# A change to a kernel

A Trainium2 kernel in raw Bass. Each change is traced through the code before it is run; then its result is given, and at the end why.

## The inputs

From the reference program:

~~~python
kernel_name = 'mk_flamingo_gated_d1_seqx_r4_59e8da'
~~~

The reference program's inputs, by name, type and shape:

~~~text
x: float32 [4, 512, 512]
fside_BxS2xS2_0: float32 [4, 512, 512]
ctx_1024: float32 [4, 512, 256]
g_xattn: float32 [1]
g_ffn: float32 [1]
L0_ffn_gate_w: float32 [16, 512]
L0_ffn_w_gate: float32 [16, 512, 352]
L0_ffn_w_up: float32 [16, 512, 352]
L0_ffn_w_down: float32 [16, 352, 512]
L0_ffn_ws_gate: float32 [512, 704]
L0_ffn_ws_up: float32 [512, 704]
L0_ffn_ws_down: float32 [704, 512]
~~~

## The kernel

This version passes the check below. Parts that the changes do not touch are left out, as marked.

~~~python
from contextlib import ExitStack
import concourse.bass as bass
from concourse import mybir
ALU = mybir.AluOpType
ACT = mybir.ActivationFunctionType
AX = mybir.AxisListType
F32 = mybir.dt.float32
R32 = mybir.dt.float32r
BF16 = mybir.dt.bfloat16
U32 = mybir.dt.uint32
P = 128
BANK = 512
LN_EPS = 1e-5
Q_EPS = 1e-6
QMAX = 127.0
MAGIC = 12582912.0
EXP_MIN = -87.33654
def flamingo_block(nc, x, guw, dw, g_x, g_f, gate_w, w_gate, w_up, w_down, s_gate, s_up, s_down, out):
    B, T, D = x.shape
    I2 = dw.shape[2]
    E, _, I = w_gate.shape
# ... lines 22 to 24 left out
    J = T // P
    C = D // P
    C2 = I2 // P
# ... lines 28 to 35 left out
    assert T == BANK and D == BANK and 2 * SREST == P and 2 * I2 == D and HALF == 2 and M == 3 and E % 2 == 0
# ... lines 37 to 44 left out
    x2n_dram = nc.dram_tensor("x2n_scratch", (B * T, D), F32).ap()
    eo_dram = nc.dram_tensor("expert_out_scratch", (E * CAP, D), F32).ap()
# ... lines 47 to 49 left out
    def place(cursor, name, shape, dt=F32):
        n = 2 if dt == BF16 else 4
        for k in shape[1:]:
            n *= k
        at = cursor[0]
        cursor[0] += -(-n // 32) * 32
        return nc.alloc_sbuf_tensor_at(name, shape, dt, offset=at)
    cur = [base]
    x2 = place(cur, "x2", [P, B, J, D])
    ident = place(cur, "ident", [P, P])
    ident_b = place(cur, "ident_b", [P, P], BF16)
    ones = place(cur, "ones", [P, P])
    before = place(cur, "before", [P, P])
# ... lines 63 to 70 stand in the diff
    gate_hi = place(cur, "gate_hi", [P, C, E], R32)
    gate_lo = place(cur, "gate_lo", [P, C, E], R32)
    wts = place(cur, "wts", [P, 2, NT])
    slots = place(cur, "slots", [P, 2, NT], U32)
# ... lines 75 to 78 left out
    w1 = place(cur, "w1", [P, J, D])
    xn = place(cur, "xn", [P, J, D])
    xr = place(cur, "xr", [P, J, D], BF16)
    wr = place(cur, "wr", [P, J, D], BF16)
    q_x = place(cur, "q_x", [P, C, T], BF16)
    q_w = place(cur, "q_w", [P, C, D], BF16)
    diag_a = place(cur, "diag_a", [P, D])
    row_s_a = place(cur, "row_s_a", [P, D])
    row_w_a = place(cur, "row_w_a", [P, D])
    y = place(cur, "y", [P, J, D])
    route = cur[0]
    w2 = place(cur, "w2", [P, J, I2])
    gated = place(cur, "gated", [P, J, I2])
    ar = place(cur, "ar", [P, J, I2], BF16)
    wr2 = place(cur, "wr2", [P, J, I2], BF16)
# ... lines 94 to 103 stand in the diff
    shared = cur[0]
    xt_hi = place(cur, "xt_hi", [P, C, T], R32)
    xt_lo = place(cur, "xt_lo", [P, C, T], R32)
    sgu_at = cur[0]
# ... lines 108 to 110 left out
    sd_lo = place(cur, "sd_lo", [P, MS, D], R32)
    sd_hi = place(cur, "sd_hi", [P, MS, D], R32)
# ... lines 113 to 116 left out
    raw_sd = place([sd_at], "raw_sd", [P, MS, D])
    cur = [route]
# ... lines 119 to 125 left out
    r_seq = place(cur, "r_seq", [P, 2, B, E])
# ... lines 127 to 129 left out
    cur = [region]
    raw_gu, raw_d, w_hi, w_lo, wd_hi, wd_lo, ex_xhi, ex_xlo, eo, xg = ([None, None] for _ in range(10))
    raw_gu[0] = place(cur, "raw_gu0", [P, 2, C, I])
    raw_d[0] = place(cur, "raw_d0", [P, M, D])
    w_hi[0] = place(cur, "w_hi0", [P, 2, C, I], R32)
    w_lo[0] = place(cur, "w_lo0", [P, 2, C, I], R32)
    xg[0] = place(cur, "xg0", [P, HALF, D])
    assert cur[0] <= route
    cur = [route]
    xg[1] = place(cur, "xg1", [P, HALF, D])
    wd_hi[0] = place(cur, "wd_hi0", [P, M, D], R32)
    wd_lo[0] = place(cur, "wd_lo0", [P, M, D], R32)
    assert cur[0] <= shared
    cur = [shared]
    raw_gu[1] = place(cur, "raw_gu1", [P, 2, C, I])
    raw_d[1] = place(cur, "raw_d1", [P, M, D])
    w_hi[1] = place(cur, "w_hi1", [P, 2, C, I], R32)
    w_lo[1] = place(cur, "w_lo1", [P, 2, C, I], R32)
    wd_hi[1] = place(cur, "wd_hi1", [P, M, D], R32)
    wd_lo[1] = place(cur, "wd_lo1", [P, M, D], R32)
# ... lines 150 to 152 left out
    cur = [sd_at]
    ex_xhi[1] = place(cur, "ex_xhi1", [P, C, CAP], R32)
    ex_xlo[1] = place(cur, "ex_xlo1", [P, C, CAP], R32)
    for q in range(2):
        eo[q] = place(cur, f"eo{q}", [P, HALF, D])
    ex_hhi = place(cur, "ex_hhi", [P, M, CAP], R32)
    ex_hlo = place(cur, "ex_hlo", [P, M, CAP], R32)
    ex_silu = place(cur, "ex_silu", [P, 2, CAP])
    ex_hid = place(cur, "ex_hid", [P, 2, CAP])
    cur = [region]
# ... lines 163 to 169 stand in the diff
            return ctx.enter_context(nc.semaphore(name))
        ps_a = ctx.enter_context(nc.psum_tensor("ps_a", [P, 2, BANK], F32))
        ps_gu = ctx.enter_context(nc.psum_tensor("ps_gu", [P, 2, BANK], F32))
        ps_d = ctx.enter_context(nc.psum_tensor("ps_d", [P, 4, BANK], F32))
        ps_xt = ps_a[:, :, :].rearrange("p u (c n) -> p (u c) n", n=CAP)
        x0_in, x_in, w1_in, w2_in, gates_in, router_in = (sem(n) for n in ("x0_in", "x_in", "w1_in", "w2_in", "gates_in", "router_in"))
        sgu_in, sd_in = sem("sgu_in"), sem("sd_in")
        x2n_out = sem("x2n_out")
        const_ready, masks_ready, tanh_done = sem("const_ready"), sem("masks_ready"), sem("tanh_done")
        router_t, router_hi, router_lo = sem("router_t"), sem("router_hi"), sem("router_lo")
        sgu_hi, sgu_lo, sdn_hi, sdn_lo = sem("sgu_hi"), sem("sgu_lo"), sem("sdn_hi"), sem("sdn_lo")
        full, free = [sem("full_a"), sem("full_b")], [sem("free_a"), sem("free_b")]
# ... lines 182 to 195 stand in the diff
            sem("pos_done"), sem("table_mm"), sem("idx_ready"), sem("routed"))
        raw_in = [sem("raw_in0"), sem("raw_in1")]
        xg_in = [sem("xg_in0"), sem("xg_in1")]
        eo_out = [sem("eo_out0"), sem("eo_out1")]
        col_done, ex_xt, ex_xh, ex_x = sem("col_done"), sem("ex_xt"), sem("ex_xh"), sem("ex_x")
        ex_whi, ex_wlo, ex_wdhi, ex_wdlo = sem("ex_whi"), sem("ex_wlo"), sem("ex_wdhi"), sem("ex_wdlo")
        ex_gu, ex_sg, ex_h, ex_hi, ex_lo, ex_d, ex_eo = (
            sem(n) for n in ("ex_gu", "ex_sg", "ex_h", "ex_hi", "ex_lo", "ex_d", "ex_eo"))
        cols_staged = sem("cols_staged")
        slot_cols, got_in, sum_half, summed, out_done = (
            sem("slot_cols"), [[sem(f"got_in{k}_{half}") for half in "ab"] for k in range(2)], sem("sum_half"), sem("summed"), sem("out_done"))
        block = ctx.enter_context(nc.Block())
        LA, LB = 0, 1
        COUNT = (A_UNITS, B_UNITS)
        SPARE = ((ps_d[:, 0, :], ps_d[:, 1, :], ps_d[:, 2, :]), (ps_d[:, 3, :], ps_gu[:, 0, :], ps_gu[:, 1, :]))
        def bank(layer, n=0, wide=False):
            return SPARE[layer][n - 1] if wide and n else ps_a[:, layer, :]
        def unit(layer, b, u):
            return COUNT[layer] * b + u + 1
        @block.sync
        def _(sp):
            def load_w1(b):
                sp.dma_start(w1[:], guw_v[b]).then_inc(w1_in, 16)
            def load_w2(b):
                sp.dma_start(w2[:], dw_v[b]).then_inc(w2_in, 16)
# ... lines 221 to 226 left out
            def store_x2n(b):
                sp.wait_ge(x2n_done, b + 1)
# ... lines 229 to 232 left out
            sp.dma_start(x2[:, 0], x_v[0]).then_inc(x0_in, 16)
            load_w1(0)
            sp.dma_start(y[0:E, 0, :], gate_w).then_inc(router_in, 16)
            sp.dma_start(tg[:, 0:1], g_x.rearrange("(a n) -> a n", a=1).broadcast_to((P, 1))).then_inc(gates_in, 16)
            sp.dma_start(tg[:, 1:2], g_f.rearrange("(a n) -> a n", a=1).broadcast_to((P, 1))).then_inc(gates_in, 16)
            load_w2(0)
            sp.dma_start(x2[:, 1:B], x_v[1:B].rearrange("b p j d -> p b j d")).then_inc(x_in, 16)
            whole, rest = slice(0, MFULL * P), slice(MFULL * P, IS)
            for n, (src, part, at) in enumerate(((sg_v, whole, 0), (su_v, whole, MFULL * P),
                                                 (sg_v, rest, 2 * MFULL * P), (su_v, rest, 2 * MFULL * P + SREST))):
                width = part.stop - part.start
                sp.dma_start(raw_sgu[:, :, at:at + width], src[:, :, part]).then_inc(sgu_in, 16)
# ... lines 245 to 247 left out
            sp.wait_ge(qw_done[LA], 1)
            load_w1(1)
            with sp.Fori(1, B - 1) as r:
                sp.wait_ge(qw_done[LB], r)
                load_w2(r)
                sp.wait_ge(qw_done[LA], r + 1)
                load_w1(r + 1)
                store_x2n(r - 1)
            sp.wait_ge(qw_done[LB], B - 1)
            load_w2(B - 1)
            store_x2n(B - 2)
            sp.wait_ge(gated_done, B)
            load_raw(0, 0)
            store_x2n(B - 1)
            sp.wait_ge(sh_gu, MS * B)
            load_raw(1, 1)
            def step(e, q):
# ... lines 265 to 269 left out
            step(0, 0)
            with sp.Fori(0, E // 2 - 2) as r:
                step(2 * r + 1, 1)
                store_eo(2 * r, 0)
                step(2 * r + 2, 0)
                store_eo(2 * r + 1, 1)
            step(E - 3, 1)
# ... lines 277 to 280 left out
            with sp.Fori(0, B) as b:
                for half in range(2):
                    j = slice(half * J // 2, (half + 1) * J // 2)
                    sp.wait_ge(summed, 2 * b + half + 1)
                    sp.dma_start(out_v[b][:, j], x2[:, b, j]).then_inc(out_done, 16)
            sp.wait_ge(out_done, 16 * 2 * B)
        @block.gpsimd
        def _(pool):
            pool.memset(ident[:], 0.0).then_inc(const_ready, 1)
            pool.memset(ones[:], 1.0).then_inc(const_ready, 1)
# ... lines 291 to 296 stand in the diff
                      allow_small_or_imprecise_dtypes=True).then_inc(const_ready, 1)
# ... lines 298 to 323 stand in the diff
                pool.wait_ge(sgu_hi, 1)
                pool.tensor_tensor(sw_lo[:, c0:c1, :], raw_sgu[:, c0:c1, :], sw_hi[:, c0:c1, :].bitcast(F32),
                                   ALU.subtract).then_inc(sgu_lo, 1)
            def split_shared_down():
                pool.wait_ge(sdn_hi, 1)
                pool.tensor_tensor(sd_lo[:, 0:MFULL, :], raw_sd[:, 0:MFULL, :], sd_hi[:, 0:MFULL, :].bitcast(F32),
                                   ALU.subtract)
# ... lines 331 to 349 stand in the diff
            with pool.Fori(2, B) as r:
                iteration(r, r - 1)
            iteration(None, B - 1)
            def gather(e, q):
                pool.tensor_copy(idx_col[:, q, :], idx[:, :, e]).then_inc(col_done, 1)
                pool.wait_ge(col_done, e + 1)
                pool.sem_inc(cols_staged, 1)
# ... lines 357 to 359 left out
            pool.wait_ge(x2n_out, 16 * B)
            pool.wait_ge(free[LB], unit(LB, B - 1, B_LGT))
# ... lines 362 to 365 left out
            def step(e, q):
                pool.wait_ge(ex_xt, e + 1)
                gather(e + 2, q)
            step(0, 0)
            with pool.Fori(0, E // 2 - 2) as r:
                step(2 * r + 1, 1)
                step(2 * r + 2, 0)
            step(E - 3, 1)
            pool.wait_ge(eo_out[0], 16 * (E // 2))
            pool.wait_ge(eo_out[1], 16 * (E // 2))
            def gather_rows(b, k):
# ... lines 377 to 379 left out
                pool.sem_inc(cols_staged, 1)
# ... lines 381 to 387 left out
            with pool.Fori(1, B // 2) as r:
# ... lines 389 to 392 left out
        def _(act):
            act.wait_ge(gates_in, 32)
            act.activation(tg[:], tg[:], ACT.Tanh).then_inc(tanh_done, 1)
            def split_shared():
                act.wait_ge(sgu_in, 64)
                act.activation(sw_hi[:], raw_sgu[:], ACT.Copy).then_inc(sgu_hi, 1)
            def split_shared_down():
                act.wait_ge(sd_in, 32)
                act.activation(sd_hi[:, 0:MFULL, :], raw_sd[:, 0:MFULL, :], ACT.Copy)
                act.activation(sd_hi[0:SREST, MFULL, :], raw_sd[0:SREST, MFULL, :], ACT.Copy).then_inc(sdn_hi, 1)
            def copy_row(layer, b, u, dst, scale=1.0):
                act.wait_ge(full[layer], unit(layer, b, u))
                act.activation(dst[:], bank(layer), ACT.Copy, scale=scale).then_inc(free[layer], 1)
            def quantise(b, src, inv, dst, steps, scaled, done):
                act.wait_ge(steps, b + 1)
                for j in range(J):
                    last = act.activation(src[:, j, :], src[:, j, :], ACT.Copy, bias=MAGIC, scale=inv[:, j:j + 1])
                last.then_inc(scaled, 1)
                rounded(b, src, dst, scaled, done)
            def rounded(b, src, dst, scaled, done):
                act.wait_ge(scaled, b + 1)
                act.activation(dst[:], src[:], ACT.Copy, bias=-MAGIC).then_inc(done, 1)
            def integers(layer, b, u0, u, dst, wide=False, n0=0):
                act.wait_ge(full[layer], unit(layer, b, u0 + u))
# ... lines 417 to 422 stand in the diff
            def x_hi(b, wide):
                for c in range(C):
                    act.wait_ge(full[LB], unit(LB, b, B_X2T + c))
                    act.activation(xt_hi[:, c, :], bank(LB, c, wide), ACT.Copy).then_inc(xt_hi_done, 1)
            def logits(b):
                act.wait_ge(full[LB], unit(LB, b, B_LG))
                act.activation(diag_b[0:E, :], bank(LB)[0:E, :], ACT.Copy).then_inc(free[LB], 1)
            def token_logits(b):
                act.wait_ge(full[LB], unit(LB, b, B_LGT))
                act.activation(lg[:].rearrange("p (b j) e -> p b (j e)", j=J)[:, b], bank(LB)[:, 0:J * E],
                               ACT.Copy).then_inc(free[LB], 1)
            def sh(f, m):
# ... lines 435 to 437 left out
                if m == MFULL:
                    act.wait_ge(sh_lo, n)
                    act.activation(sh_hid[0:SREST, 1 - m % 2, :], ps_gu[SREST:P, 0, :], ACT.Copy)
                act.activation(sh_hid[0:k, m % 2, :], ps_gu[0:k, 0, :], ACT.Silu).then_inc(sh_sg, 1)
                act.wait_ge(sh_h, n + 1)
                act.wait_ge(sh_ring, n + 1)
                act.activation(sh_hhi[0:k, m % RING, :], sh_hid[0:k, m % 2, :], ACT.Copy).then_inc(sh_hi, 1)
            def iteration(a, b, f):
# ... lines 446 to 455 stand in the diff
                    copy_row(LA, a, A_S, row_s_a)
                if b is not None:
                    integers(LB, b, B_QA, 0, q_a)
                    quantise(b, w2, small[LB]["w_inv"], wr2, w_steps[LB], w_scaled[LB], qw_done[LB])
                    copy_row(LB, b, B_WSTEP, row_w_b, scale=tg[:, 0:1])
                    integers(LB, b, B_QW, 0, q_w2)
                sh_chunk(3)
                if a is not None:
# ... lines 464 to 470 stand in the diff
                    integers(LA, a, A_QW, 0, q_w, f is None, 2)
                    integers(LA, a, A_QW, 1, q_w, f is None, 2)
                sh_chunk(5)
# ... lines 474 to 482 left out
            act.wait_ge(router_t, 1)
            act.activation(gate_hi[:], ps_gu[:, 0, 0:C * E].rearrange("p (c e) -> p c e", c=C),
                           ACT.Copy).then_inc(router_hi, 1)
# ... lines 486 to 492 stand in the diff
                act.wait_ge(raw_in[q], 64 * k + 64)
                act.activation(w_hi[q][:], raw_gu[q][:], ACT.Copy).then_inc(ex_whi, 1)
            def weights_d(e, q):
                act.activation(wd_hi[q][:, 0:M - 1, :], raw_d[q][:, 0:M - 1, :], ACT.Copy)
                act.activation(wd_hi[q][0:ROWS[M - 1], M - 1, :], raw_d[q][0:ROWS[M - 1], M - 1, :],
                               ACT.Copy).then_inc(ex_wdhi, 1)
            def tokens(e, q):
                act.wait_ge(ex_xt, e + 1)
                act.activation(ex_xhi[q][:], ps_xt, ACT.Copy).then_inc(ex_xh, 1)
            def hidden(e, q, m, first):
                n, k = M * e + m, ROWS[m]
                if first and m == 0:
                    act.wait_ge(sh_sum, B)
# ... lines 506 to 510 left out
                act.activation(ex_hhi[0:k, m, :], ex_hid[0:k, (q + m) % 2, :], ACT.Copy).then_inc(ex_hi, 1)
            def rows_out(e, k, q):
# ... lines 513 to 515 left out
                act.activation(eo[q][:], ps_d[:, 2 * q:2 * q + 2, :], ACT.Copy).then_inc(ex_eo, 1)
            def step(e, k, q, first=False, last=False, evict=True):
# ... lines 518 to 530 left out
            for m in range(MS):
                sh(B - 1, m)
# ... lines 533 to 537 left out
            step(0, 0, 0, first=True)
            step(1, 0, 1, evict=False)
            step(2, 1, 0, evict=False)
            with act.Fori(1, E // 2 - 1) as r:
                step(2 * r + 1, r, 1)
                step(2 * r + 2, r + 1, 0)
            step(E - 1, E // 2 - 1, 1, last=True)
            rows_out(E - 1, E // 2 - 1, 1)
        @block.vector
        def _(dve):
            links = [0, 0]
            LINKS = (LINKS_A, LINKS_B)
            def link(ins, layer, b):
                links[layer] += 1
                ins.then_inc(chain[layer], 1)
# ... lines 553 to 572 stand in the diff
                                  ALU.max).then_inc(free[layer], 1)
            def ratio(layer, b, u, w_max, x_max):
                sm, width = small[layer], w_max.shape[1]
                w = sm["recip_w"][:, 0:width]
                dve.wait_ge(free[layer], unit(layer, b, u))
                link(dve.tensor_scalar(w, w_max, Q_EPS, None, ALU.max), layer, b)
# ... lines 579 to 603 stand in the diff
                dve.wait_ge(full[LA], unit(LA, a, A_RS))
                dve.tensor_tensor(xn[:], xn[:], bank(LA, 1, wide).unsqueeze(1).broadcast_to((P, J, D)),
                                  ALU.mult).then_inc(free[LA], 1)
# ... lines 607 to 620 stand in the diff
                                         scalar=small[layer]["x_step"][:, j:j + 1], in1=row[:],
                                         op0=ALU.mult, op1=ALU.mult).then_inc(free[layer], 1)
            def sh(f, m):
                n = MS * f + m
# ... lines 625 to 627 left out
                dve.tensor_tensor(sh_hid[0:k, m % 2, :], sh_hid[0:k, m % 2, :], up, ALU.mult).then_inc(sh_h, 1)
                dve.wait_ge(sh_hi, n + 1)
                dve.tensor_tensor(sh_hlo[0:k, m % RING, :], sh_hid[0:k, m % 2, :],
                                  sh_hhi[0:k, m % RING, :].bitcast(F32), ALU.subtract).then_inc(sh_lo, 1)
            def sh_add(f):
                dve.wait_ge(sh_ring, RING + MS * f + MS)
                for j in range(J):
                    last = dve.scalar_tensor_tensor(out=x2[:, f, j, :], in0=ps_d[:, j, :], scalar=tg[:, 1:2],
                                                    in1=x2[:, f, j, :], op0=ALU.mult, op1=ALU.add)
                last.then_inc(sh_sum, 1)
            def iteration(a, b, f):
                links[:] = [0, 0]
                def sh_chunk(m):
                    if f is not None:
                        sh(f, m)
# ... lines 643 to 663 stand in the diff
                sh_chunk(1)
                if b is not None:
                    second_activations(b)
                if a is not None:
# ... lines 668 to 676 stand in the diff
                sh_chunk(3)
                if b is not None:
                    if not (isinstance(b, int) and b == 0):
                        dve.wait_ge(x2n_out, 16 * b)
# ... lines 681 to 695 stand in the diff
                if b is not None:
                    dve.wait_ge(free[LB], unit(LB, b, B_Y + J - 1))
                    link(dve.tensor_tensor(x2[:, b], x2[:, b], y[:], ALU.add), LB, b)
# ... lines 699 to 710 stand in the diff
                sh_chunk(5)
                for c in range(C):
                    if a is not None and c > 0:
                        dequantise(LA, a, A_H, c, row_w_a, xn, f is None)
                    if b is not None:
                        dve.wait_ge(xt_hi_done, C * b + c + 1)
                        dve.tensor_tensor(xt_lo[:, c, :], bank(LB, c, f is None), xt_hi[:, c, :].bitcast(F32),
                                          ALU.subtract).then_inc(free[LB], 1)
                if a is not None:
                    dve.wait_ge(silu_done, a + 1)
                    dve.tensor_tensor(gated[:], gated[:], xn[:, :, I2:D], ALU.mult).then_inc(gated_done, 1)
                if f is not None:
                    sh_add(f)
                assert links[LA] in (0, LINKS_A) and links[LB] in (0, LINKS_B), links
            iteration(0, None, None)
            dve.wait_ge(router_hi, 1)
            dve.tensor_tensor(gate_lo[:], ps_gu[:, 0, 0:C * E].rearrange("p (c e) -> p c e", c=C),
                              gate_hi[:].bitcast(F32), ALU.subtract).then_inc(router_lo, 1)
            iteration(1, 0, None)
            with dve.Fori(2, B) as r:
                iteration(r, r - 1, r - 2)
            iteration(None, B - 1, B - 2)
# ... lines 733 to 737 left out
            def per_tile(ap):
                return ap.unsqueeze(2).broadcast_to((P, NT, E))
            last_f = B - 1
            rev = rev_e[:].unsqueeze(1).broadcast_to((P, NT, E))
# ... lines 742 to 744 left out
            dve.wait_ge(free[LB], unit(LB, B - 1, B_LGT))
# ... lines 746 to 763 left out
            for b in range(1, B):
                last = dve.tensor_tensor(r_seq[:, 1, b, :], r_seq[:, 1, b - 1, :], r_seq[:, 0, b - 1, :], ALU.add)
                then(last) if b < B - 1 else last.then_inc(seq_done, 1)
# ... lines 767 to 808 left out
            def weights_gu(e, q, g):
                if g == 0:
                    dve.wait_ge(ex_whi, e + 1)
                dve.tensor_tensor(w_lo[q][:, g], raw_gu[q][:, g], w_hi[q][:, g].bitcast(F32),
                                  ALU.subtract).then_inc(ex_wlo, 1)
            def weights_d(e, q):
# ... lines 815 to 818 left out
                dve.tensor_tensor(wd_lo[q][0:k, M - 1, :], raw_d[q][0:k, M - 1, :], wd_hi[q][0:k, M - 1, :].bitcast(F32),
                                  ALU.subtract).then_inc(ex_wdlo, 1)
            def tokens(e, q):
                dve.wait_ge(ex_xh, e + 1)
                dve.tensor_tensor(ex_xlo[q][:], ps_xt, ex_xhi[q][:].bitcast(F32), ALU.subtract).then_inc(ex_x, 1)
            def hidden(e, q, m):
                n, k = M * e + m, ROWS[m]
                dve.wait_ge(ex_sg, n + 1)
                dve.tensor_tensor(ex_hid[0:k, (q + m) % 2, :], ex_silu[0:k, (q + m) % 2, :],
                                  ps_gu[0:k, (q + m) % 2, CAP:2 * CAP], ALU.mult).then_inc(ex_h, 1)
                dve.wait_ge(ex_hi, n + 1)
                dve.tensor_tensor(ex_hlo[0:k, m, :], ex_hid[0:k, (q + m) % 2, :], ex_hhi[0:k, m, :].bitcast(F32),
                                  ALU.subtract).then_inc(ex_lo, 1)
            def step(e, q, last=False):
# ... lines 833 to 842 left out
            dve.wait_ge(x2n_out, 16 * B)
# ... lines 844 to 853 left out
            def add_rows(b, r, k, half):
# ... lines 855 to 862 left out
                for j in tiles:
                    last = dve.scalar_tensor_tensor(out=x2_b[:, j, :], in0=got[:, k, j, 1, :], scalar=w_b[:, 1, j:j + 1],
                                                    in1=x2_b[:, j, :], op0=ALU.mult, op1=ALU.add)
                last.then_inc(summed, 1)
            with dve.Fori(0, B // 2) as r:
# ... lines 868 to 871 left out
        def _(pe):
            def three(dst, a_hi, a_lo, b_hi, b_lo, start, stop):
                pe.matmul(dst, a_hi, b_hi, start=start, stop=False)
                pe.matmul(dst, a_hi, b_lo, start=False, stop=False)
                return pe.matmul(dst, a_lo, b_hi, start=False, stop=stop)
            pe.wait_ge(masks_ready, 3)
            def empty(layer, b, u, spare=False):
                if spare:
                    return
                if u > 0 or not (isinstance(b, int) and b == 0):
                    pe.wait_ge(free[layer], unit(layer, b, u) - 1)
            def turned_maxima(layer, b, u, sem_, src):
                pe.wait_ge(sem_, b + 1)
                empty(layer, b, u)
                for c in range(C):
                    last = pe.transpose(bank(layer)[:, c * P:(c + 1) * P], src[:, c * P:(c + 1) * P], ident[:])
                last.then_inc(full[layer], 1)
            def turned_integers(layer, b, u0, c0, sem_, src, n=0, wide=False):
                pe.wait_ge(sem_, b + 1)
                out16 = bank(layer, n, wide).bitcast(BF16)
                for c in (c0, c0 + 1):
                    if c % 2 == 0:
                        empty(layer, b, u0 + c // 2, wide and n > 0)
                    for j in range(J):
                        at = (c % 2 * J + j) * P
# ... lines 897 to 906 stand in the diff
                    last = pe.matmul(bank(layer, j, wide), qx[:, c, j * P:(j + 1) * P], qw[:, c, :], start=(c == 0), stop=(c == n - 1))
                last.then_inc(full[layer], 1)
            def sh_up(f, m, halves=(0, 1)):
                n = MS * f + m
                if halves[0] == 0:
                    if m == 0:
                        pe.wait_ge(free[LB], unit(LB, f, B_X2T + C - 1))
# ... lines 914 to 934 left out
            def iteration(a, b, f):
# ... lines 936 to 944 left out
                def second_product(j):
                    if b is not None:
                        integer_product(LB, b, B_Y, j, C2, q_a, q_w2, f is None)
                def turned_tokens(c):
                    if b is not None:
                        empty(LB, b, B_X2T + c, f is None and c > 0)
                        for j in range(J):
                            last = pe.transpose(bank(LB, c, f is None)[:, j * P:(j + 1) * P], y[:, j, c * P:(c + 1) * P], ident[:])
                        last.then_inc(full[LB], 1)
                up(0, (0,))
                if b is not None:
                    turned_maxima(LB, b, B_T, pm_done[LB], row_w_b)
# ... lines 957 to 963 stand in the diff
                if a is not None:
                    turned_maxima(LA, a, A_XT, pmx_done, diag_a)
                up(2)
                down(1, (0, 1))
# ... lines 968 to 979 stand in the diff
                up(3, (1,))
                second_product(0)
                down(2, (0, 1))
                up(4, (0,))
# ... lines 984 to 990 stand in the diff
                down(2, (2, 3))
                second_product(3)
                if a is not None:
                    turned_integers(LA, a, A_QX, 2, qx_done[LA], xr, 1, f is None)
                down(3, (0, 1))
                if a is not None:
                    turned_integers(LA, a, A_QW, 0, qw_done[LA], wr, 2, f is None)
                down(3, (2, 3))
                if a is not None:
                    turned_integers(LA, a, A_QW, 2, qw_done[LA], wr, 3, f is None)
# ... lines 1001 to 1003 left out
                if b is not None:
                    pe.wait_ge(x2n_done, b + 1)
# ... lines 1006 to 1016 left out
                if b is not None:
                    empty(LB, b, B_LG)
                    if isinstance(b, int) and b == 0:
# ... lines 1020 to 1023 left out
                    last.then_inc(full[LB], 1)
                    empty(LB, b, B_LGT)
                    pe.sem_inc(logits_staged, 1)
                    for j in range(J):
                        last = pe.transpose(bank(LB)[:, j * E:(j + 1) * E], diag_b[0:E, j * P:(j + 1) * P], ident[0:E, 0:E])
                    last.then_inc(full[LB], 1)
            pe.sem_inc(sh_ring, RING)
# ... lines 1031 to 1091 left out
            def down(e, q, m, evicted=True):
                n, k = M * e + m, ROWS[m]
                pe.wait_ge(ex_lo, n + 1)
                if m == 0:
                    pe.wait_ge(ex_wdlo, e + 1)
                    if not evicted:
                        pe.wait_ge(sh_sum, B)
# ... lines 1099 to 1105 left out
            def step(e, k, q, first=False, last=False, evicted=True):
# ... lines 1107 to 1143 left out
~~~

## The check

Each version is built for the chip and then run in the instruction-level simulator with its race detector on. The run must end, and the outputs must be finite and agree with the reference within bounds. A version can fail by a data race, a semaphore race, a deadlock, NaN or inf, wrong values, a read of memory that it has not written, or a refusal by the build. The simulator fills memory that was never written with NaN and refuses most reads of bytes that still belong to an earlier tile.

## Change 1, to the kernel above

~~~diff
--- before.py
+++ after.py
@@ -63,8 +63,9 @@
     slot_no = place(cur, "slot_no", [P, CAP])
     rev_e = place(cur, "rev_e", [P, E])
     tok_parts = place(cur, "tok_parts", [P, 3, NT])
-    powers = place(cur, "powers", [P, 2, J])
-    ln_eps = place(cur, "ln_eps", [P, J])
+    powers = place(cur, "powers", [P, 2, B * J])
+    ln_eps = place(cur, "ln_eps", [P, B * J])
+    zeros = place(cur, "zeros", [P, B * J])
     after_wait = place(cur, "after_wait", [P, 1])
     tg = place(cur, "tg", [P, 2])
     lg = place(cur, "lg", [P, NT, E])
@@ -94,10 +95,13 @@
     q_a = place(cur, "q_a", [P, C2, T], BF16)
     q_w2 = place(cur, "q_w2", [P, C2, D], BF16)
     diag_b = place(cur, "diag_b", [P, D])
-    row_s_b = place(cur, "row_s_b", [P, D])
+    row_s_b = place(cur, "row_s_b", [P, I2])
     row_w_b = place(cur, "row_w_b", [P, D])
     bn = [place(cur, f"bn_{n}", [P, J, 6]) for n in "ab"]
-    mv = [place(cur, f"mv_{n}", [P, J, 2]) for n in "ab"]
+    mv_a = place(cur, "mv_a", [P, B, J, 2])
+    var_a, rstd_a, mean_rstd_a, shift_a = (place(cur, f"{n}_all", [P, B, J]) for n in ("var", "rstd", "mean_rstd", "shift"))
+    mv_b = place(cur, "mv_b", [P, J, 2])
+    s_rs_b = place(cur, "s_rs_b", [P, 2, C2])
     small = [{n: place(cur, f"{n}_{layer}", [P, J]) for n in (
         "var_eps", "rstd", "amax_w", "amax_x", "recip_w", "ratio", "root", "smooth", "rsmooth",
         "x_max", "w_max", "x_step", "x_inv", "w_step", "w_inv")} for layer in "ab"]
@@ -163,7 +167,7 @@
     got = place(cur, "got", [P, 2, J, 2, D])
     A_WT, A_XT, A_S, A_RS, A_WSTEP, A_QX, A_QW, A_H, A_UNITS = 0, 1, 2, 3, 4, 5, 7, 9, 13
     B_T, B_S, B_QA, B_WSTEP, B_QW, B_Y, B_X2T, B_LG, B_LGT, B_UNITS = 0, 1, 2, 3, 4, 5, 9, 13, 14, 15
-    LINKS_A, LINKS_B = 9, 11
+    LINKS_A, LINKS_B = 5, 8
     RING = 3
     with ExitStack() as ctx:
         def sem(name):
@@ -182,14 +186,16 @@
         chain, var_done, rstd_done, ratio_done, root_done, pm_done = (
             [sem(f"{n}_{layer}") for layer in "ab"]
             for n in ("chain", "var_done", "rstd_done", "ratio_done", "root_done", "pm_done"))
-        smooth_diag, step_diag, ws_done, x_steps, w_steps, x_scaled, w_scaled, qx_done, qw_done = (
+        smooth_ready, step_ready, ws_done, x_steps, w_steps, x_scaled, w_scaled, qx_done, qw_done = (
             [sem(f"{n}_{layer}") for layer in "ab"]
-            for n in ("smooth_diag", "step_diag", "ws_done", "x_steps", "w_steps", "x_scaled", "w_scaled",
+            for n in ("smooth_ready", "step_ready", "ws_done", "x_steps", "w_steps", "x_scaled", "w_scaled",
                       "qx_done", "qw_done"))
         xn_done, pmx_done, silu_done, gated_done = sem("xn_done"), sem("pmx_done"), sem("silu_done"), sem("gated_done")
+        row_copied = sem("row_copied")
         x2n_done, xt_hi_done, logits_staged = sem("x2n_done"), sem("xt_hi_done"), sem("logits_staged")
         sh_gu, sh_sg, sh_h, sh_hi, sh_lo, sh_ring, sh_sum = (
             sem(n) for n in ("sh_gu", "sh_sg", "sh_h", "sh_hi", "sh_lo", "sh_ring", "sh_sum"))
+        stats_done = sem("stats_done")
         rt_key = sem("rt_key")
         rt, r_exp_done, seq_done, rank_done = sem("rt"), sem("r_exp_done"), sem("seq_done"), sem("rank_done")
         pos_done, table_mm, idx_ready, routed = (
@@ -291,6 +297,7 @@
             pool.memset(powers[:, 0, :], 0.5).then_inc(const_ready, 1)
             pool.memset(powers[:, 1, :], -0.5).then_inc(const_ready, 1)
             pool.memset(ln_eps[:], LN_EPS).then_inc(const_ready, 1)
+            pool.memset(zeros[:], 0.0).then_inc(const_ready, 1)
             pool.iota(slot_no[:], [[1, CAP]], base=0, channel_multiplier=0,
                       allow_small_or_imprecise_dtypes=True).then_inc(const_ready, 1)
             pool.iota(rev_e[:], [[-1, E]], base=E, channel_multiplier=0,
@@ -298,26 +305,37 @@
             for n, (pattern, by_p) in enumerate((([[0, B], [0, J]], J), ([[0, B], [1, J]], 0), ([[T, B], [0, J]], 0))):
                 pool.iota(tok_parts[:, n, :], pattern, base=0, channel_multiplier=by_p,
                           allow_small_or_imprecise_dtypes=True).then_inc(const_ready, 1)
-            pool.wait_ge(const_ready, 10)
+            pool.wait_ge(const_ready, 11)
             pool.affine_select(out=ident[:], in_=ident[:], compare_op=ALU.not_equal, fill=1.0, base=0,
                                pattern=[[-1, P]], channel_multiplier=1).then_inc(masks_ready, 1)
             pool.affine_select(out=before[:], in_=ones[:], compare_op=ALU.is_gt, fill=0.0, base=0,
                                pattern=[[1, P]], channel_multiplier=-1).then_inc(masks_ready, 1)
             pool.wait_ge(masks_ready, 2)
             pool.tensor_copy(ident_b[:], ident[:]).then_inc(masks_ready, 1)
-            def norm_scale(layer, b):
-                sm, done = small[layer], rstd_done[layer]
-                pool.wait_ge(var_done[layer], b + 1)
-                pool.tensor_tensor(sm["var_eps"][:], mv[layer][:, :, 1], ln_eps[:], ALU.add).then_inc(done, 1)
+            def norm_a(n, b0, b1):
+                done, w = rstd_done[LA], (b1 - b0) * J
+                all_ = [t[:, b0:b1, :].rearrange("p b j -> p (b j)") for t in (var_a, rstd_a, mean_rstd_a, shift_a)]
+                mean, var = (mv_a[:, b0:b1, :, k].rearrange("p b j -> p (b j)") for k in range(2))
+                pool.wait_ge(var_done[LA], b1)
+                pool.tensor_tensor(all_[0], var, ln_eps[:, 0:w], ALU.add).then_inc(done, 1)
+                pool.wait_ge(done, 4 * n + 1)
+                pool.tensor_tensor(all_[1], all_[0], powers[:, 1, 0:w], ALU.pow).then_inc(done, 1)
+                pool.wait_ge(done, 4 * n + 2)
+                pool.tensor_tensor(all_[2], mean, all_[1], ALU.mult).then_inc(done, 1)
+                pool.wait_ge(done, 4 * n + 3)
+                pool.tensor_tensor(all_[3], zeros[:, 0:w], all_[2], ALU.subtract).then_inc(done, 1)
+            def norm_b(b):
+                sm, done = small[LB], rstd_done[LB]
+                pool.wait_ge(var_done[LB], b + 1)
+                pool.tensor_tensor(sm["var_eps"][:], mv_b[:, :, 1], ln_eps[:, 0:J], ALU.add).then_inc(done, 1)
                 pool.wait_ge(done, 2 * b + 1)
-                pool.tensor_tensor(sm["rstd"][:], sm["var_eps"][:], powers[:, 1, :], ALU.pow).then_inc(done, 1)
+                pool.tensor_tensor(sm["rstd"][:], sm["var_eps"][:], powers[:, 1, 0:J], ALU.pow).then_inc(done, 1)
             def root(layer, b, width):
                 sm = small[layer]
                 pool.wait_ge(ratio_done[layer], b + 1)
                 pool.tensor_tensor(sm["root"][:, 0:width], sm["ratio"][:, 0:width], powers[:, 0, 0:width],
                                    ALU.pow).then_inc(root_done[layer], 1)
-            def smooth_weights(layer, b, w, row, width, u):
-                pool.wait_ge(free[layer], unit(layer, b, u))
+            def smooth_weights(layer, b, w, row, width):
                 pool.tensor_tensor(w[:], w[:], row[:].unsqueeze(1).broadcast_to((P, J, width)),
                                    ALU.mult).then_inc(ws_done[layer], 1)
             def split_shared(c0, c1):
@@ -331,19 +349,23 @@
                 pool.tensor_tensor(sd_lo[0:SREST, MFULL, :], raw_sd[0:SREST, MFULL, :],
                                    sd_hi[0:SREST, MFULL, :].bitcast(F32), ALU.subtract).then_inc(sdn_lo, 1)
             def iteration(a, b, split_here=False):
-                if a is not None:
-                    norm_scale(LA, a)
+                if isinstance(a, int) and a == 0:
+                    norm_a(0, 0, 1)
                 if b is not None:
                     root(LB, b, C2)
-                    smooth_weights(LB, b, w2, row_s_b[:, 0:I2], I2, B_S)
+                    pool.wait_ge(row_copied, b + 1)
+                    smooth_weights(LB, b, w2, row_s_b, I2)
                 if a is not None:
                     root(LA, a, C)
-                    smooth_weights(LA, a, w1, row_s_a, D, A_S)
+                    pool.wait_ge(free[LA], unit(LA, a, A_S))
+                    smooth_weights(LA, a, w1, row_s_a, D)
+                if isinstance(a, int) and a == 0:
+                    norm_a(1, 1, B)
                 if split_here:
                     split_shared(0, C // 2)
                     split_shared(C // 2, C)
                 if b is not None:
-                    norm_scale(LB, b)
+                    norm_b(b)
             iteration(0, None)
             iteration(1, 0, split_here=True)
             split_shared_down()
@@ -417,6 +439,17 @@
                 src = bank(layer, n0 + u, wide).bitcast(BF16)
                 act.activation(dst[:, 2 * u:2 * u + 2, :], src.rearrange("p (c t) -> p c t", c=2),
                                ACT.Copy).then_inc(free[layer], 1)
+            def normalise_a(a):
+                act.wait_ge(rstd_done[LA], 4 if isinstance(a, int) and a == 0 else 8)
+                if isinstance(a, int) and a == 0:
+                    act.wait_ge(x0_in, 16)
+                else:
+                    act.wait_ge(x_in, 16)
+                    act.wait_ge(gated_done, a)
+                for j in range(J):
+                    last = act.activation(xn[:, j, :], x2[:, a, j, :], ACT.Identity, bias=shift_a[:, a, j:j + 1],
+                                          scale=rstd_a[:, a, j:j + 1])
+                last.then_inc(xn_done, 1)
             def layer_silu(a):
                 act.wait_ge(free[LA], unit(LA, a, A_H + J - 1))
                 act.activation(gated[:], xn[:, :, 0:I2], ACT.Silu).then_inc(silu_done, 1)
@@ -446,10 +479,13 @@
                 def sh_chunk(m):
                     if f is not None:
                         sh(f, m)
+                if a is not None:
+                    normalise_a(a)
                 sh_chunk(0)
                 sh_chunk(1)
                 if b is not None:
-                    copy_row(LB, b, B_S, row_s_b)
+                    act.wait_ge(full[LB], unit(LB, b, B_S))
+                    act.activation(row_s_b[:], bank(LB)[:, 0:I2], ACT.Copy).then_inc(row_copied, 1)
                     quantise(b, gated, small[LB]["x_inv"], ar, x_steps[LB], x_scaled[LB], qx_done[LB])
                 sh_chunk(2)
                 if a is not None:
@@ -464,7 +500,7 @@
                     quantise(a, xn, small[LA]["x_inv"], xr, x_steps[LA], x_scaled[LA], qx_done[LA])
                     copy_row(LA, a, A_WSTEP, row_w_a)
                     integers(LA, a, A_QX, 0, q_x, f is None)
-                    rounded(a, w1, wr, w_scaled[LA], qw_done[LA])
+                    quantise(a, w1, small[LA]["w_inv"], wr, w_steps[LA], w_scaled[LA], qw_done[LA])
                     integers(LA, a, A_QX, 1, q_x, f is None)
                 sh_chunk(4)
                 if a is not None:
@@ -486,7 +522,7 @@
             split_shared()
             split_shared_down()
             iteration(1, 0, None)
-            with act.Fori(2, B) as r:
+            for r in range(2, B):
                 iteration(r, r - 1, r - 2)
             iteration(None, B - 1, B - 2)
             def weights_gu(e, k, q):
@@ -553,20 +589,32 @@
                 dve.wait_ge(chain[layer], LINKS[layer] * b + links[layer])
             def partial(src, dst):
                 return dve.tensor_reduce(dst, src.rearrange("p j d -> p d j"), AX.X, ALU.max, apply_absolute_value=True)
-            def moments(layer, b, n):
-                for j in range(J):
-                    last = dve.bn_stats(bn[layer][:, j, :], x2[:, n, j, :])
-                link(last, layer, b)
+            def moments_a(a):
+                if a > 0:
+                    dve.wait_ge(var_done[LA], a)
                 dve.memset(after_wait[:], 0.0)
                 for j in range(J):
-                    last = dve.bn_aggr(mv[layer][:, j, :], bn[layer][:, j, :])
-                last.then_inc(var_done[layer], 1)
-            def normalise(layer, b, dst, done):
-                dve.wait_ge(rstd_done[layer], 2 * b + 2)
+                    last = dve.bn_stats(bn[LA][:, j, :], x2[:, a, j, :])
+                last.then_inc(stats_done, 1)
+                dve.wait_ge(stats_done, a + 1)
+                dve.memset(after_wait[:], 0.0)
                 for j in range(J):
-                    last = dve.tensor_scalar(dst[:, j, :], x2[:, b, j, :], mv[layer][:, j, 0:1],
-                                             small[layer]["rstd"][:, j:j + 1], ALU.subtract, ALU.mult)
-                last.then_inc(done, 1)
+                    last = dve.bn_aggr(mv_a[:, a, j, :], bn[LA][:, j, :])
+                last.then_inc(var_done[LA], 1)
+            def moments_b(b):
+                for j in range(J):
+                    last = dve.bn_stats(bn[LB][:, j, :], x2[:, b, j, :])
+                link(last, LB, b)
+                dve.memset(after_wait[:], 0.0)
+                for j in range(J):
+                    last = dve.bn_aggr(mv_b[:, j, :], bn[LB][:, j, :])
+                last.then_inc(var_done[LB], 1)
+            def normalise_b(b):
+                dve.wait_ge(rstd_done[LB], 2 * b + 2)
+                for j in range(J):
+                    last = dve.tensor_scalar(y[:, j, :], x2[:, b, j, :], mv_b[:, j, 0:1],
+                                             small[LB]["rstd"][:, j:j + 1], ALU.subtract, ALU.mult)
+                last.then_inc(x2n_done, 1)
             def largest(layer, b, u, dst, width):
                 dve.wait_ge(full[layer], unit(layer, b, u))
                 dve.tensor_reduce(dst, bank(layer)[:, 0:width * P].rearrange("p (c q) -> p c q", q=P), AX.X,
@@ -579,25 +627,21 @@
                 link(dve.reciprocal(w, w), layer, b)
                 dve.scalar_tensor_tensor(out=sm["ratio"][:, 0:width], in0=x_max, scalar=Q_EPS, in1=w,
                                          op0=ALU.max, op1=ALU.mult).then_inc(ratio_done[layer], 1)
-            def diagonals(layer, diag, src, n):
-                for c in range(n):
-                    last = dve.tensor_scalar(diag[:, c * P:(c + 1) * P], ident[:], small[layer][src][:, c:c + 1], None,
-                                             ALU.mult)
-                return last
-            def smoothing(layer, b, diag, diag_r, n):
-                sm = small[layer]
+            def smoothing(layer, b, smooth, rsmooth, n):
+                ready = smooth_ready[layer]
                 dve.wait_ge(root_done[layer], b + 1)
-                link(dve.tensor_scalar(sm["smooth"][:, 0:n], sm["root"][:, 0:n], Q_EPS, None, ALU.max), layer, b)
-                last = diagonals(layer, diag, "smooth", n)
-                if layer == LA:
-                    last.then_inc(smooth_diag[layer], 1)
-                link(dve.reciprocal(sm["rsmooth"][:, 0:n], sm["smooth"][:, 0:n]), layer, b)
-                diagonals(layer, diag_r, "rsmooth", n).then_inc(smooth_diag[layer], 1)
+                dve.tensor_scalar(smooth, small[layer]["root"][:, 0:n], Q_EPS, None, ALU.max).then_inc(ready, 1)
+                dve.wait_ge(ready, 2 * b + 1)
+                dve.reciprocal(rsmooth, smooth).then_inc(ready, 1)
             def step_sizes(layer, b, which, src, done):
                 sm = small[layer]
                 link(dve.tensor_reduce(sm[which + "_max"][:], src[:], AX.X, ALU.max, apply_absolute_value=True), layer, b)
-                link(dve.tensor_scalar(sm[which + "_step"][:], sm[which + "_max"][:], Q_EPS, 1.0 / QMAX,
-                                       ALU.max, ALU.mult), layer, b)
+                step = dve.tensor_scalar(sm[which + "_step"][:], sm[which + "_max"][:], Q_EPS, 1.0 / QMAX, ALU.max, ALU.mult)
+                if which == "w":
+                    step.then_inc(step_ready[layer], 1)
+                    dve.wait_ge(step_ready[layer], b + 1)
+                else:
+                    link(step, layer, b)
                 dve.reciprocal(sm[which + "_inv"][:], sm[which + "_step"][:]).then_inc(done, 1)
             def first_activations(a, wide):
                 dve.wait_ge(free[LA], unit(LA, a, A_S))
@@ -607,14 +651,15 @@
                 dve.wait_ge(free[LA], unit(LA, a, A_RS))
                 step_sizes(LA, a, "x", xn, x_steps[LA])
             def second_activations(b):
-                dve.wait_ge(free[LB], unit(LB, b, B_S))
-                link(dve.tensor_tensor(gated[:], gated[:], row_s_b[:, I2:2 * I2].unsqueeze(1).broadcast_to((P, J, I2)),
+                dve.wait_ge(full[LB], unit(LB, b, B_S))
+                link(dve.tensor_tensor(gated[:], gated[:], bank(LB)[:, I2:2 * I2].unsqueeze(1).broadcast_to((P, J, I2)),
                                        ALU.mult), LB, b)
+                dve.wait_ge(row_copied, b + 1)
+                dve.sem_inc(free[LB], 1)
                 step_sizes(LB, b, "x", gated, x_steps[LB])
-            def weight_steps(layer, b, w, diag):
+            def weight_steps(layer, b, w):
                 dve.wait_ge(ws_done[layer], b + 1)
                 step_sizes(layer, b, "w", w, w_steps[layer])
-                diagonals(layer, diag, "w_step", J).then_inc(step_diag[layer], 1)
             def dequantise(layer, b, u0, j, row, dst, wide):
                 dve.wait_ge(full[layer], unit(layer, b, u0 + j))
                 dve.scalar_tensor_tensor(out=dst[:, j, :], in0=bank(layer, j, wide),
@@ -643,21 +688,19 @@
                 if b is not None:
                     dve.wait_ge(gated_done, b + 1)
                     partial(gated[:], row_w_b[:, I2:2 * I2]).then_inc(pm_done[LB], 1)
-                if a is not None:
-                    dve.wait_ge(x0_in if b is None else x_in, 16)
-                    dve.memset(after_wait[:], 0.0)
-                    moments(LA, a, a)
+                if isinstance(a, int) and a == 0:
+                    dve.wait_ge(x0_in, 16)
+                    moments_a(0)
                 if b is not None:
                     w_x = small[LB]["amax_w"]
                     largest(LB, b, B_T, w_x[:], 2 * C2)
                     ratio(LB, b, B_T, w_x[:, 0:C2], w_x[:, C2:2 * C2])
                 sh_chunk(0)
                 if b is not None:
-                    smoothing(LB, b, diag_b, diag_b[:, I2:2 * I2], C2)
+                    smoothing(LB, b, s_rs_b[:, 0, :], s_rs_b[:, 1, :], C2)
                 if a is not None:
                     dve.wait_ge(w1_in, 16 * a + 16)
                     partial(w1[:], row_w_a[:]).then_inc(pm_done[LA], 1)
-                    normalise(LA, a, xn, xn_done)
                     dve.wait_ge(xn_done, a + 1)
                     partial(xn[:], diag_a[:]).then_inc(pmx_done, 1)
                     largest(LA, a, A_WT, small[LA]["amax_w"][:], C)
@@ -668,9 +711,13 @@
                     largest(LA, a, A_XT, small[LA]["amax_x"][:], C)
                     ratio(LA, a, A_XT, small[LA]["amax_w"][:], small[LA]["amax_x"][:])
                 if b is not None:
-                    weight_steps(LB, b, w2, diag_b)
-                if a is not None:
-                    smoothing(LA, a, diag_a, row_w_a, C)
+                    weight_steps(LB, b, w2)
+                if a is not None:
+                    smoothing(LA, a, small[LA]["smooth"][:], small[LA]["rsmooth"][:], C)
+                if isinstance(a, int) and a == 0:
+                    dve.wait_ge(x_in, 16)
+                    for n in range(1, B):
+                        moments_a(n)
                 sh_chunk(2)
                 if a is not None:
                     first_activations(a, f is None)
@@ -681,15 +728,9 @@
                     dve.wait_ge(free[LB], unit(LB, b, B_WSTEP))
                     dequantise(LB, b, B_Y, 0, row_w_b, y, f is None)
                 if a is not None:
-                    weight_steps(LA, a, w1, diag_a)
+                    weight_steps(LA, a, w1)
                 if b is not None:
                     dequantise(LB, b, B_Y, 1, row_w_b, y, f is None)
-                if a is not None:
-                    dve.wait_ge(w_steps[LA], a + 1)
-                    for j in range(J):
-                        last = dve.tensor_scalar(w1[:, j, :], w1[:, j, :], small[LA]["w_inv"][:, j:j + 1], MAGIC,
-                                                 ALU.mult, ALU.add)
-                    last.then_inc(w_scaled[LA], 1)
                 if b is not None:
                     dequantise(LB, b, B_Y, 2, row_w_b, y, f is None)
                     dequantise(LB, b, B_Y, 3, row_w_b, y, f is None)
@@ -699,12 +740,12 @@
                     dve.memset(after_wait[:], 0.0)
                 sh_chunk(4)
                 if b is not None:
-                    moments(LB, b, b)
+                    moments_b(b)
                 if a is not None:
                     dve.wait_ge(w2_in, 16 * a + 16)
                     partial(w2[:], row_w_b[:, 0:I2])
                 if b is not None:
-                    normalise(LB, b, y, x2n_done)
+                    normalise_b(b)
                 if a is not None:
                     dve.wait_ge(free[LA], unit(LA, a, A_WSTEP))
                     dequantise(LA, a, A_H, 0, row_w_a, xn, f is None)
@@ -897,10 +938,13 @@
                         last = pe.transpose(out16[:, at:at + P], src[:, j, c * P:(c + 1) * P], ident_b[:])
                     if c % 2:
                         last.then_inc(full[layer], 1)
-            def row(layer, b, u, sem_, count, diag, n=0, wide=False):
+            def row(layer, b, u, sem_, count, cols, n=0, wide=False):
                 pe.wait_ge(sem_, count)
                 empty(layer, b, u, wide and n > 0)
-                pe.matmul(bank(layer, n, wide), ones[:], diag[:], start=True, stop=True).then_inc(full[layer], 1)
+                for c in range(C):
+                    last = pe.matmul(bank(layer, n, wide)[:, c * P:(c + 1) * P], cols[:, c:c + 1].broadcast_to((P, P)), ident[:],
+                                     start=True, stop=True)
+                last.then_inc(full[layer], 1)
             def integer_product(layer, b, u0, j, n, qx, qw, wide):
                 empty(layer, b, u0 + j, wide and j > 0)
                 for c in range(n):
@@ -957,7 +1001,7 @@
                 up(0, (1,))
                 up(1)
                 if b is not None:
-                    row(LB, b, B_S, smooth_diag[LB], b + 1, diag_b)
+                    row(LB, b, B_S, smooth_ready[LB], 2 * b + 2, s_rs_b[:].rearrange("p k c -> p (k c)"))
                 if a is not None:
                     turned_maxima(LA, a, A_WT, pm_done[LA], row_w_a)
                 down(0)
@@ -968,12 +1012,12 @@
                 if b is not None:
                     turned_integers(LB, b, B_QA, 0, qx_done[LB], ar)
                 if a is not None:
-                    row(LA, a, A_S, smooth_diag[LA], 2 * a + 1, diag_a)
+                    row(LA, a, A_S, smooth_ready[LA], 2 * a + 1, small[LA]["smooth"])
                 down(1, (2, 3))
                 if a is not None:
-                    row(LA, a, A_RS, smooth_diag[LA], 2 * a + 2, row_w_a, 1, f is None)
-                if b is not None:
-                    row(LB, b, B_WSTEP, step_diag[LB], b + 1, diag_b)
+                    row(LA, a, A_RS, smooth_ready[LA], 2 * a + 2, small[LA]["rsmooth"], 1, f is None)
+                if b is not None:
+                    row(LB, b, B_WSTEP, step_ready[LB], b + 1, small[LB]["w_step"])
                 up(3, (0,))
                 if b is not None:
                     turned_integers(LB, b, B_QW, 0, qw_done[LB], wr2)
@@ -984,7 +1028,7 @@
                 second_product(1)
                 up(4, (1,))
                 if a is not None:
-                    row(LA, a, A_WSTEP, step_diag[LA], a + 1, diag_a)
+                    row(LA, a, A_WSTEP, step_ready[LA], a + 1, small[LA]["w_step"])
                 second_product(2)
                 if a is not None:
                     turned_integers(LA, a, A_QX, 0, qx_done[LA], xr, 0, f is None)
~~~

### Trace

1. Hunks, in order.
- Constants: `powers` and `ln_eps` widen to `B * J`; `zeros` is new.
- Buffers: `row_s_b` shrinks to `[P, I2]`; `mv` splits into `mv_a`, `mv_b`; `var_a`, `rstd_a`, `mean_rstd_a`, `shift_a`, `s_rs_b` are new.
- `LINKS_A, LINKS_B` go from 9, 11 to 5, 8.
- Semaphores: `smooth_ready`, `step_ready` replace the `_diag` pair; `row_copied`, `stats_done` are new.
- Pool: `zeros` memset, `const_ready` wait 11, `norm_a`, `norm_b`, waits moved out of `smooth_weights`.
- ACT: `normalise_a` writes `xn`; the `B_S` copy reads half of `bank(LB)` and increments `row_copied`; `w1` goes through `quantise`; the loop is unrolled.
- DVE: `moments_a`, `moments_b`, `normalise_b`; `diagonals` removed; `second_activations` reads PSUM and issues `sem_inc(free[LB], 1)`; the `w1` scaling is removed.
- PE: `row` becomes C matmuls with a broadcast column against `ident`.

2. Shapes. T = D = 512, J = C = 4, I2 = 256, C2 = 2. `bank(LB)` is `ps_a[:, 1, :]`, one bank of 512 fp32.

3. Space. `assert cur[0] <= shared` needs `xg1` 4096 + 6144 + 6144 = 16384 bytes from `route`. `w2`, `gated`, `ar`, `wr2`, `q_a`, `q_w2` give 4096 + 4096 + 4 × 2048 = 16384 before `diag_b`, so the 1 KiB lost in `row_s_b` leaves the assert true. Other growth is small.

4. Counters. `const_ready`: ident, ones, two powers, ln_eps, zeros, two iotas, three token iotas make 11. Links for A: `ratio` 2, x steps 2, w steps 1, total 5; the old count adds moments 1, smoothing 2, w step 1 and gives 9. Links for B: `ratio` 2, `gated` multiply 1, x steps 2, w steps 1, the `x2` add 1, `moments_b` 1, total 8; adding 3 gives the old 11. Both constants agree.

5. Layer-A statistics. `moments_a(0)` follows `x0_in`; `moments_a(1..B-1)` follow `x_in`. Can `bn_stats` overwrite `bn[LA]` under the previous `bn_aggr`? `dve.wait_ge(var_done[LA], a)` prevents it. `norm_a(0, 0, 1)` waits `var_done` 1 and takes `rstd_done[LA]` to 4; `norm_a(1, 1, B)` waits `var_done` B and takes it from 5 to 8, with waits at 5, 6, 7. Could increment 5 stand in for increment 4 at ACT's wait for 4? Pool reaches `norm_a(1, ...)` only past `ratio_done[LA]` 1, which follows DVE's `xn_done` wait, hence ACT's wait. The merge `(b j)` on `mv_a[..., k]` has steps 8 and 2, which merge into one step of 2. `zeros` is written before `const_ready` 11.

6. `normalise_a`. It computes x·rstd − mean·rstd, the same value as before. For a ≥ 1 the last readers of the old `xn` are the Silu and the `gated` multiply; `act.wait_ge(gated_done, a)` follows both, since that multiply waits on `silu_done`. DVE's read waits `xn_done` a + 1. DVE's later write of `x2[:, b]` comes an iteration after that wait. No cycle arises: DVE issues all moments in iteration 0 without needing anything from ACT's iteration 1.

7. PE `row`. Matmul c gives out[m, n] = Σ_k cols[k, c]·ident[k, n] = cols[n, c], so columns c·128..c·128+127 carry the row. Four `start=True` writes to disjoint columns of one bank do not accumulate, and `first_mm` clears bits, not data (the Trainium skill, "PSUM — Partial Sum Buffer"). For `B_S`, `s_rs_b` flattens to smooth0, smooth1, rsmooth0, rsmooth1, so columns 0:256 hold smooth and 256:512 rsmooth, matching both readers. Both operands are fp32 in SBUF with a real partition step. On a zero free step in the stationary operand the Trainium skill does not say; this stays an open build risk. `smooth_ready` runs 1, 2 for b = 0, then 3, 4, and 2B − 1, 2B at the end; the even increment is issued after DVE's wait on the odd one, so PE's waits `2 * a + 1` and `2 * a + 2` each name one producer. `step_ready` b + 1 comes from the instruction that writes `w_step`.

8. The `B_S` unit, first at b = 0 in `iteration(1, 0, None)`. PE raises `full[LB]` to `unit(LB, 0, B_S)` = 2. ACT runs `act.wait_ge(full[LB], unit(LB, b, B_S))`, then `act.activation(row_s_b[:], bank(LB)[:, 0:I2], ACT.Copy).then_inc(row_copied, 1)`. DVE runs `dve.wait_ge(full[LB], unit(LB, b, B_S))`, then `tensor_tensor(gated[:], gated[:], bank(LB)[:, I2:2 * I2]...)`. Both read all 128 partitions of bank 1 of `ps_a`. Does anything order the two reads?
- `dve.wait_ge(row_copied, b + 1)` stands after the multiply and after its `link` wait, so it orders only the release of the bank.
- DVE's earlier waits on ACT are `xn_done` 2, from `normalise_a(1)`, which precedes the copy. With f = None the `sh_chunk` calls are empty.
- ACT's waits before the copy are `rstd_done`, `x_in`, `gated_done` 1 and `full[LB]`; none follows the multiply. Its next wait on DVE, `x_steps[LB]`, comes after the copy.
- For b = 1 (value 17) and b = B − 1, `sh_chunk(1)` ties DVE to `sh_hi` and ACT to `sh_h`; both increments precede the two reads.
The old code had one PSUM reader, ACT, and DVE read SBUF after `free[LB]`. The same PSUM page states that two engines on one bank and quadrant collide, a ScalarE read with a VectorE read included and at disjoint columns too. The two reads are unordered on every b, so this is a bank conflict.

9. Release of that unit. `dve.sem_inc(free[LB], 1)` is issued after the `link` wait on the multiply and after `row_copied`, so both reads have completed; `free[LB]` goes 1 to 2 once, and PE's `empty(LB, 0, B_QA)` waits for 2. Pool's read of `row_s_b` waits `row_copied` b + 1. The next ACT write of `row_s_b` follows `full[LB]` of b + 1, behind `B_WSTEP`, `step_ready` and `ws_done`.

10. `w1` on ACT. `quantise` waits `w_steps[LA]` a + 1, which follows `ws_done` and the DVE reduce; it increments `w_scaled` once and `qw_done` once, as the removed block and `rounded` did together. `diag_b` is now written only by `logits`, after `full[LB]` at `B_LG`. `norm_b` and `normalise_b` keep the counts 2b + 1 and 2b + 2.

11. Weighing. Counters, link totals, values and buffer reuse close. The broadcast stationary operand is a possible refusal with no printed evidence for it. The unordered ScalarE and VectorE reads of `bank(LB)` at `B_S` lack an ordering on every schedule and are first met at b = 0. The remaining doubt is whether the detector reports two reads of disjoint columns. The forecast is a PSUM bank conflict, reported as a data race.

Verdict before the run: it fails with a data race (chance of passing: 30 in 100).

### Result

The version failed with a data race.

~~~text
PsumBankConflict: PSUM bank conflict (core 0): DVE READ(ps_a) and the earlier Activation READ(ps_a) both use PSUM bank 1, partitions 0-31, and nothing orders them: the earlier instruction is Activation instruction #31 and engine DVE is only synchronized with Activation instructions through #30.
Prior Instruction I-730 : ACT Activation wait:S[full_b]>=2 out=[dt.float32@row_s_b_87_set:[[256, 128], [1, 256]]] in=[dt.float32@ps_a_set+512:[[1024, 128], [1, 256]], 0, 1, 0] func=ActivationFunctionType.Copy  update:S[row_copied]++1
Current Instruction I-1407 : DVE TensorTensor wait:S[full_b]>=2 out=[dt.float32@gated_81_set:[[1024, 128], [1, 1024]]] in=[dt.float32@gated_81_set:[[1024, 128], [1, 1024]], dt.float32@ps_a_set+768:[[1024, 128], [0, 4], [1, 256]]] op=AluOpType.mult  update:S[chain_b]++1
~~~

## Trying a fix

Step 8 already found this fault. DVE TensorTensor I-1407 and Activation I-730 both wait only for S[full_b]>=2 and read ps_a bank 1; DVE has seen Activation only through #30, while the copy is #31. The existing `dve.wait_ge(row_copied, b + 1)` must stand before the multiply.

~~~diff
--- before.py
+++ after.py
@@ -653,7 +653,7 @@
             def second_activations(b):
                 dve.wait_ge(full[LB], unit(LB, b, B_S))
+                dve.wait_ge(row_copied, b + 1)
                 link(dve.tensor_tensor(gated[:], gated[:], bank(LB)[:, I2:2 * I2].unsqueeze(1).broadcast_to((P, J, I2)),
                                        ALU.mult), LB, b)
-                dve.wait_ge(row_copied, b + 1)
                 dve.sem_inc(free[LB], 1)
                 step_sizes(LB, b, "x", gated, x_steps[LB])
~~~

The copy increments `row_copied` on completion, so the multiply now starts after ACT's read. Its `link` wait still precedes `dve.sem_inc(free[LB], 1)`, so PE gets the bank after both reads. No count or space changes. Of DVE's work, ACT's copy needs only `sh_chunk(1)` and what comes earlier, so no cycle arises. The remaining risk is a later fault that the stop at b = 0 hid, such as the broadcast stationary column or the other new waits; a pass is likely. Chance of passing: 85 in 100.

The patched version passed the check.

The run confirms that the earlier `row_copied` wait removes the reported conflict and that nothing behind it fails the check; the patched version was not run on a chip. The patch cures the fault. It gives up only the overlap of the two reads, which the bank does not allow. The wait on `full[LB]` is kept, although `row_copied` already implies it.

## Why change 1 failed

The deciding rule comes from the Trainium skill, "PSUM — Partial Sum Buffer", and the message agrees: two engines may not touch one bank and quadrant at once, even for two reads of disjoint columns. Before the change ACT alone read this unit, and DVE read `row_s_b` in SBUF after `free[LB]`.

A chip would be harmed whenever the two reads overlap (not run): that page reports `PSUM_COLLISION`, status 1004, and mostly wrong data for colliding readers.

The trace in hindsight. Step 8 decided it, and its finding holds. Step 4's totals recount to 11, 5 and 8, and the patched version keeps all three. The result settles step 11's doubt: the checker reports two reads of disjoint columns. The build accepted the broadcast stationary operand in `row`, step 7's doubt, and it stands unchanged in the patched version; on a chip it is not run. Step 6's "the same value as before" is true only up to rounding: the old code subtracted the mean from x before it scaled, and the new code adds a shift that Pool has already rounded. The outputs stayed within the bounds. Step 3 took `HALF`, `M` from the assert; step 4's link count and step 8's list of ACT waits cross left-out lines (part of `sh` on both engines, and ACT's lines 474 to 482), which the trace did not say.

To carry over. When a change gives one bank and quadrant of PSUM a second reader on another engine, check that waits, directly or through other engines, order the start of one read after the completion of the other; a shared wait on the producer, disjoint columns, or a wait placed after the read do not separate them.
